# A change to a kernel

A Trainium2 kernel in raw Bass for eight cores. Each change is traced through the code before it is run; then its result is given, and at the end why.

## The inputs

The reference program's inputs, by name, type and shape, before any split over the cores:

~~~text
L0_attn_a_x: float32 [4, 512, 256]
L0_attn_a_qkv_w: float32 [16, 48]
L0_attn_a_conv_w0: float32 [8, 1, 3, 3]
L0_attn_a_conv_b0: float32 [8]
L0_attn_a_conv_w1: float32 [8, 1, 3, 3]
L0_attn_a_conv_b1: float32 [8]
L0_attn_a_proj_w: float32 [16, 16]
L0_attn_a_proj_b: float32 [16]
L0_attn_a_ln_w: float32 [16]
L0_attn_a_ln_b: float32 [16]
L0_attn_b_w_qkv: float32 [768, 256]
L0_attn_b_b_qkv: float32 [768]
L0_ffn_gate_W_packed: int32 [2048, 128]
L0_ffn_gate_scales: float32 [2048, 8]
L0_ffn_up_W_packed: int32 [2048, 128]
L0_ffn_up_scales: float32 [2048, 8]
L0_ffn_down_W_packed: int32 [256, 1024]
L0_ffn_down_scales: float32 [256, 64]
~~~

## The kernel

This version passes the check below. Parts that the changes do not touch are left out, as marked.

~~~python
from contextlib import ExitStack
import numpy as np
import concourse.bass as bass
from concourse import mybir
P = 128
CORES = 8
PAIR = 2
ROWS, D = 512, 256
RT = ROWS // P
OWN = ROWS // PAIR
QT = OWN // P
GRP = 32
OGRP = GRP // PAIR
KT = D // P
CH = 16
HCH = CH // 2
WIN = 8
HALVES = D // (WIN * CH)
WG = RT * HALVES
BLK = WIN * HCH
F = 2048
NCH = F // P
QB = 32
NH, HD = 16, 16
HG = P // HD
OW = 2 * HD + 1
CHUNK = 4
PR = 3
EPS = 1e-5
NEG = -1e30
X_EXP = 11
W_EXP = 12
I_EXP = -8
WB_EXP = 6
MAX_EXP = 8
MQK, MKQ = 2 * P, P // PAIR
C_ID = 0
C_MQK = C_ID + P
C_MKQ = C_MQK + MQK
C_COS = C_MKQ + MKQ
C_SIN = C_COS + ROWS
C_ALL = C_SIN + ROWS
QK_STRIP = {1: (0, 512), 0: (512, 256)}
KQ_STRIP = {3: (0, 64), 0: (64, 256), 1: (320, 192), 2: (512, 128)}
STRIPS = 640
PAD = MKQ
SIDE = PAD + STRIPS // 2
KEYS_OF = ({0: (0, P), 1: (1, 0)}, {0: (0, 2 * P), 1: (1, P), 2: (1, 2 * P), 3: (0, 0)})
PICKED = 4
MATRICES = ("gate", "up", "down")
QUARTERS = 4
PIECE = F // QUARTERS
PIECES = ((0, 0), (1, 0), (2, 0), (0, 1), (1, 1), (2, 1), (0, 2), (1, 2), (2, 2), (0, 3), (1, 3), (2, 3))
READY = {piece: n + 1 for n, piece in enumerate(PIECES)}
EARLY = 3
SIGNALS = """
# ... lines 57 to 74 left out
LASTING = """
x_taken x_rows_in attn_b_weights_in a_back0 a_back1 codes_in0 codes_in1 codes_in2 codes_decoded weight_f32_ready weight_hi_ready weight_lo_ready x_out_stored
""".split() + [f"scales_in{n}" for n in range(len(PIECES))]
def program(nc, x, x_rows, a_qkv_blocks, a_shifted_blocks, a_proj_blocks, a_taps, a_conv_bias, a_proj_w, a_rows,
# ... lines 79 to 82 left out
    ALU = mybir.AluOpType
    ACT = mybir.ActivationFunctionType
    AX = mybir.AxisListType
    ctx = ExitStack()
    with ctx:
        def sb(name, shape, dt=f32):
            return ctx.enter_context(nc.sbuf_tensor(name, shape, dt))
        s = {}
        for name in SIGNALS + LASTING:
            s[name] = ctx.enter_context(nc.semaphore(name))
# ... lines 93 to 112 left out
        wb_hi = sb("wb_hi", [P, KT, 5, NH * HD], f16)
        wb_lo = sb("wb_lo", [P, KT, 5, NH * HD], f16)
# ... lines 115 to 134 left out
        xh, xl = (row_memory[:, (6 + n) * ROWS:(7 + n) * ROWS].bitcast(f16).rearrange("p (k r) -> p k r", k=KT)
                  for n in range(2))
# ... lines 137 to 140 left out
        PRODUCTS = 2 * WG * WIN * WIN * HCH
        CODES_AT = PRODUCTS
        QKV_AT = CODES_AT + 3 * F + 3 * F // 4
        TEMPS_AT = QKV_AT + 2 * F
        arena = sb("arena", [P, TEMPS_AT + 3 * RT * D])
        arena_at = [0]
        def part(shape, dt=f32):
            n = int(np.prod(shape[1:]))
            size = n * mybir.dt.size(dt) // 4
            at = arena_at[0]
            arena_at[0] = at + size
            assert arena_at[0] <= TEMPS_AT + 3 * RT * D
            v = arena[0:shape[0], at:at + size]
            if dt != f32:
                v = v.bitcast(dt)
            names = "abcd"[:len(shape) - 1]
            if len(names) == 1:
                return v
            return v.rearrange(f"p ({' '.join(names)}) -> p {' '.join(names)}",
                               **{k: n for k, n in zip(names, shape[1:])})
        banks = ctx.enter_context(nc.psum_tensor("banks", [P, 8, 512], f32))
        def bank(i, n=1):
            return banks[:, i:i + n, :].rearrange("p a b -> p (a b)")
        def chain(eng, sem):
            count = [0]
            def link(ins):
                count[0] += 1
                ins.then_inc(sem, 1)
                eng.wait_ge(sem, count[0])
            return link
        def ln_gather(dve, link, tiles):
            for j in tiles:
                ins = nc.vector.bn_aggr(mv[:, j, :], stats[:, j, :])
            link(ins)
            here = slice(tiles[0], tiles[-1] + 1)
            nc.vector.tensor_scalar(veps[:, here], mv[:, here, 1], EPS, 2.0 ** (-2 * X_EXP), ALU.add, ALU.mult
                                    ).then_inc(s["var_ready"], 1)
        def ln_root(pool, tiles, n=0):
            pool.wait_ge(s["var_ready"], n + 1)
            here = slice(tiles[0], tiles[-1] + 1)
            nc.gpsimd.tensor_tensor(rstd[:, here], veps[:, here], half_neg[:, here], ALU.pow).then_inc(s["rstd_ready"], 1)
        def ln_apply(dve, src, tiles, n=0):
            dve.wait_ge(s["rstd_ready"], n + 1)
            for j in tiles:
                nc.vector.tensor_scalar(xn[:, j, :], src[:, j, :], mv[:, j, 0:1], rstd[:, j:j + 1],
                                        ALU.subtract, ALU.mult).then_inc(s["xn_ready"], 1)
        def keep_clock(o, count):
            for _ in range(count):
                nc.tensor.matmul(o, w_hi[0][:, F - P:F], w_hi[0][:, F - ROWS:F], start=True, stop=True)
        def turned_bank(n, kt):
            return bank((6, 4)[n] + kt)
        def transpose_rows(pe, columns, wait_products, parts):
            keep_clock(bank(0), wait_products)
            for n, tiles in enumerate(parts):
                for j in tiles:
                    pe.wait_ge(s["xn_ready"], j + 1)
                    for kt in range(KT):
                        ins = nc.tensor.transpose(turned_bank(n, kt)[:, j * P:(j + 1) * P], columns(xn[:, j, :], kt), ident)
                ins.then_inc(s["xt_ready"], 1)
                keep_clock(bank(0), 1)
# ... lines 201 to 217 left out
        R = 3
# ... lines 219 to 222 left out
        LAG = 2
# ... lines 224 to 242 left out
        def wb_piece(w, n):
            return w.rearrange("p k n -> p (k n)")[:, n * D * KT:(n + 1) * D * KT]
        wb_parts = [w[:].rearrange("p k w n -> p k (w n)") for w in (wb_hi, wb_lo)]
        def window_view(t, br, which=None):
            v = t[:, :, which, :] if which is not None else t.rearrange("p a b c -> p a (b c)")
            v = v.rearrange("p a (b c) -> p a b c", c=HCH)
            return v if br == 0 else v.rearrange("p a b c -> p b a c")
        def by_channel(br, g):
            if br:
                return tuple(qk_cols[:, w, g] for w in range(2))
            return tuple(qkv_rows[:, g, w, :].rearrange("p (c t) -> p c t", t=WIN) for w in range(2))
        def by_token(br, which):
            if br:
                return v_cols[:, :, which, :].rearrange("p a (t c) -> p t a c", c=HCH)
            return qkv_rows[:, :, 2 + which, :].rearrange("p g (t c) -> p g t c", c=HCH)
        BYTE_LOW = 0x0F0F0F0F
        FLOAT_BITS = -0x71FF7200
# ... lines 260 to 272 left out
        def decode_values(dve, n):
            m, c2 = PIECES[n]
            dve.wait_ge(s["codes_decoded"], n + 1)
            dve.wait_ge(s[f"scales_in{n}"], 16)
            if n >= 2:
                dve.wait_ge(s["weight_lo_ready"], n - 1)
            g = scale[m][:, c2 * PIECE:(c2 + 1) * PIECE].unsqueeze(1).broadcast_to([P, 2, PIECE])
            nc.vector.scalar_tensor_tensor(wf[n % 2][:].rearrange("p (e n) -> p e n", e=2), mag[n % 2][:],
                                           rpow2[:, m:m + 1], g, ALU.mult, ALU.mult
                                           ).then_inc(s["weight_f32_ready"], 1)
        def piece_of(w, n):
            m, c2 = PIECES[n]
            if m < 2:
                return w[m][:].rearrange("p (k f) -> p k f", k=KT)[:, :, c2 * PIECE:(c2 + 1) * PIECE]
            return w[m][:, 2 * c2 * PIECE:2 * (c2 + 1) * PIECE].rearrange("p (c e h) -> p e c h", e=2, h=D)
        def values_of(n):
            o = wf[n % 2][:].rearrange("p (e n) -> p e n", e=2)
            return o if PIECES[n][0] < 2 else o.rearrange("p e (c h) -> p e c h", h=D)
        def weight_hi(act, n):
            act.wait_ge(s["weight_f32_ready"], n + 1)
            nc.scalar.activation(piece_of(w_hi, n), values_of(n), ACT.Copy).then_inc(s["weight_hi_ready"], 1)
        def weight_lo(dve, n):
            dve.wait_ge(s["weight_hi_ready"], n + 1)
            nc.vector.tensor_tensor(piece_of(w_lo, n), values_of(n), piece_of(w_hi, n), ALU.subtract
                                    ).then_inc(s["weight_lo_ready"], 1)
        LATE_AT = dict(zip((0, 1, 3, 4, 5, 7, 8, 9, 11), range(EARLY, len(PIECES))))
        WB_AT, WB_PIECES = NCH - 6, 5
        HALVED = {0: (0, 1, 2, 3), 3: (2, 3)}
        def halved_by(stage, n):
            return sum(len(HALVED.get(t, ())) for t in range(stage)) + HALVED[stage].index(n) + 1
        def halve(dve, stage):
            for n in HALVED[stage]:
                dve.wait_ge(s["a_product"], WG * stage + 2 * n + 2)
                lower, upper = (prod[stage % 2][:, x * HCH // 2:(x + 1) * HCH // 2, 2 * n:2 * n + 2].rearrange(
                    "p c g b -> p c (g b)") for x in range(2))
                nc.vector.tensor_tensor(lower, lower, upper, ALU.add).then_inc(s["a_halved"], 1)
# ... lines 309 to 328 left out
        def add_attention(dve, n):
            dve.wait_ge(s["x_rows_in"], 16)
            dve.wait_ge(s[f"a_back{n}"], 16 * QT)
            for j in range(n * QT, (n + 1) * QT):
                nc.vector.tensor_tensor(X[:, j], X[:, j], a_back[:, j], ALU.add).then_inc(s["x_taken"], 1)
        def prepare():
            with nc.Block() as block:
                @block.sync
                def _(sp):
                    def load_scale(n):
                        m, c2 = PIECES[n]
                        cols = slice(c2 * PIECE, (c2 + 1) * PIECE)
                        sc = (gate_scale_t, up_scale_t, down_scale_t)[m]
                        sp.dma_start(scale[m][:, cols], sc[:, cols].unsqueeze(1).broadcast_to(
                            [D // QB, QB // 2, PIECE])).then_inc(s[f"scales_in{n}"], 16)
                    def attn_a(dst, src):
                        sp.dma_start(dst, src).then_inc(s["attn_a_weights_in"], 16)
# ... lines 346 to 383 left out
                @block.gpsimd
                def _(pool):
                    nc.gpsimd.memset(half_neg[:], -0.5).then_inc(s["constants_set"], 1)
                    nc.gpsimd.memset(zeros[:], 0.0).then_inc(s["constants_set"], 1)
                    nc.gpsimd.memset(ones[:], 1.0).then_inc(s["constants_set"], 1)
                    pool.wait_ge(s["constants_set"], 3)
                    for n in range(2):
                        pool.wait_ge(s["a_var_ready"], n + 1)
                        here = slice(n * QT, (n + 1) * QT)
                        nc.gpsimd.tensor_tensor(a_rstd[:, here], a_veps[:, here], half_neg[:, here], ALU.pow
                                                ).then_inc(s["a_rstd_ready"], 1)
                    pool.wait_ge(s["a_xt_ready"], 1)
                    pool.wait_ge(s["attn_a_weights_in"], 16 * 5)
                    xt3 = xna[:].rearrange("p j (t c) -> p (j t) c", c=CH)
                    nc.gpsimd.tensor_tensor(xt3, xt3, lb.unsqueeze(1).broadcast_to([P, RT * CH, CH]), ALU.add
                                            ).then_inc(s["a_xn_biased"], 1)
                @block.scalar
                def _(act):
# ... lines 402 to 412 left out
                    for kt in range(KT):
                        nc.scalar.copy(xta[:, kt, :], bank(6 + kt)).then_inc(s["a_xt_out"], 1)
                    for kt in range(KT):
                        nc.scalar.copy(xtp[:, :, kt].rearrange("p a (i r) -> p a i r", r=4),
# ... lines 417 to 565 left out
                def _(dve):
                    link = chain(dve, s["dve_chain"])
                    nc.vector.memset(w_hi[0][:, F - ROWS:F], 0.0).then_inc(s["clock_words_set"], 1)
                    def taps_of(br, tap):
                        return conv[:, br, tap, :].unsqueeze(1).broadcast_to([P, WIN, HCH])
# ... lines 571 to 601 left out
                    def scale_max_own():
                        dve.wait_ge(s["scale_max_turned"], 1)
                        link(nc.vector.tensor_reduce(smax_own[:], bank(4)[0:3, 0:P], AX.X, ALU.max))
                        nc.vector.tensor_scalar(smax_diag[:], ident[0:3, 0:3], smax_own[:, 0:1], None, ALU.mult
                                                ).then_inc(s["scale_max_spread"], 1)
                    def take_projected():
                        dve.wait_ge(s["conv_bias_projected"], 1)
                        nc.vector.tensor_tensor(pb_, pb_, bank(5)[:, 0:CH], ALU.add).then_inc(s["conv_bias_taken"], 1)
                        dve.wait_ge(s["scale_max_all"], 1)
                        nc.vector.tensor_scalar(gmax[:], bank(4)[:, P:P + 3], 1e-30, None, ALU.max
                                                ).then_inc(s["scale_max_taken"], 1)
# ... lines 613 to 626 left out
                    def scale_powers():
                        dve.wait_ge(s["scale_max_taken"], 1)
                        link(nc.vector.tensor_scalar(pow2[:].bitcast(i32), gmax[:].bitcast(i32), 0x7F800000, None,
                                                     ALU.bitwise_and))
                        link(nc.vector.reciprocal(rpow2[:], pow2[:]))
                        link(nc.vector.tensor_scalar(rpow2[:], rpow2[:], 2.0 ** (W_EXP + 14), None, ALU.mult))
                    def softmax(br):
                        s64 = score[br][:].rearrange("p g i j -> p (g i) j")
                        S = bank(br).rearrange("p (w j) -> p w j", j=WIN)
                        dve.wait_ge(s["a_summed"], 4 * (br + 1))
                        link(nc.vector.tensor_reduce(smx[br][:], S, AX.X, ALU.max))
                        nc.vector.tensor_tensor(s64, S, smx[br][:].unsqueeze(2).broadcast_to([P, WG * WIN, WIN]),
                                                ALU.subtract).then_inc(s["a_score_shifted"], 1)
                    def probabilities(br):
                        s64 = score[br][:].rearrange("p g i j -> p (g i) j")
                        r = rsum[br][:].rearrange("p g i -> p (g i)")
                        dve.wait_ge(s["a_exp_ready"], br + 1)
                        link(nc.vector.tensor_reduce(r, s64, AX.X, ALU.add))
                        link(nc.vector.reciprocal(r, r))
                        nc.vector.tensor_tensor(s64, s64, r.unsqueeze(2).broadcast_to([P, WG * WIN, WIN]), ALU.mult
                                                ).then_inc(s["a_prob_ready"], 1)
                        dve.wait_ge(s["a_prob_ready"], br + 1)
# ... lines 649 to 677 left out
                    TH = RT * CH // 2
                    full = [P, TH, CH]
                    def half_of(t, m):
                        return t[:, m * RT * D // 2:(m + 1) * RT * D // 2].rearrange("p (t c) -> p t c", c=CH)
# ... lines 682 to 722 left out
        def gate_bank(i):
            return bank((0, 1, 6)[i % 3])
        def up_bank(i):
            return bank((2, 3, 7)[i % 3])
        def feed_forward(last):
# ... lines 728 to 730 left out
            G = ROWS // rows
            NST = NCH // G
            per_bank = tiles // 2
            def down_tile(j):
                return bank(4 + j // per_bank)[:, j % per_bank * D:(j % per_bank + 1) * D]
            with nc.Block() as block:
                @block.sync
                def _(sp):
                    if not last:
                        sp.dma_start(wb32, b_qkv_t.rearrange("(k p) w n -> p k (w n)", p=P)
                                     ).then_inc(s["b_weights_f32_in"], 16)
                        sp.wait_ge(s["b_weights_f32_in"], 16)
                    if last:
                        sp.wait_ge(s["f_done"], tiles)
                        sp.dma_start(out.rearrange("(j p) w -> p j w", p=P), xn[:, 0:tiles]
                                     ).then_inc(s["x_out_stored"], 16)
                        sp.wait_ge(s["x_out_stored"], 16)
                @block.gpsimd
                def _(pool):
                    for n, these in enumerate(parts):
                        ln_root(pool, these, n)
                @block.scalar
                def _(act):
                    nc.scalar.activation(asked[:], half_neg[:, 0:1], ACT.Gelu_apprx_tanh
                                         ).then_inc(s["gelu_table_asked"], 1)
                    for n, these in enumerate(parts):
                        act.wait_ge(s["xt_ready"], n + 1)
                        cols = slice(these[0] * P, (these[-1] + 1) * P)
                        for kt in range(KT):
                            nc.scalar.copy(xh[:, kt, cols], turned_bank(n, kt)[:, cols]).then_inc(s["xt_evacuated"], 1)
                    def gelu(i):
                        act.wait_ge(s["gate_ready"], i + 1)
                        if i >= 2:
                            act.wait_ge(s["inter_ready"], i - 1)
                        nc.scalar.activation(gl[i % 2], gate_bank(i), ACT.Gelu_apprx_tanh, scale=c_ge[:, 0:1]
                                             ).then_inc(s["gelu_ready"], 1)
                    def inter_hi(i):
                        act.wait_ge(s["inter_ready"], i + 1)
                        if i >= R:
                            act.wait_ge(s["down_used"], i - R + 1)
                        nc.scalar.copy(ih[i % R], inter[i % R]).then_inc(s["inter_hi_ready"], 1)
                    for i in range(NST):
                        gelu(i)
# ... lines 774 to 845 left out
                def _(dve):
# ... lines 847 to 858 left out
                    for n, these in enumerate(parts):
                        cols = slice(these[0] * P, (these[-1] + 1) * P)
                        for kt in range(KT):
                            dve.wait_ge(s["xt_evacuated"], KT * n + kt + 1)
                            nc.vector.tensor_tensor(xl[:, kt, cols], turned_bank(n, kt)[:, cols], xh[:, kt, cols],
                                                    ALU.subtract).then_inc(s["xt_lo_ready"], 1)
                    def inter_lo(i):
                        dve.wait_ge(s["inter_hi_ready"], i + 1)
                        if i >= R:
                            dve.wait_ge(s["down_used"], i - R + 1)
                        nc.vector.tensor_tensor(il[i % R], inter[i % R], ih[i % R], ALU.subtract
                                                ).then_inc(s["inter_lo_ready"], 1)
# ... lines 871 to 905 left out
        ks = part([67, NH, ROWS], f16)
        va = part([P, RT, NH, OW + 1], f16)
        qf = part([P, 4, ROWS])
        rsin = part([P, 4, ROWS])
        rh = part([P, 4, ROWS], f16)
        rl = part([P, 4, ROWS], f16)
        def turn_bank(t, swap):
            return bank((0, 2, 6, 6)[t] + swap)
        def turn_of(t):
            return t // 2, 1 - t % 2
        def wide(which):
            return ROWS if which else OWN
        def by_core(v):
            return v.rearrange("p (o c k) -> p o c k", o=PAIR, k=OGRP)
        def in_order(v):
            return v.rearrange("p (c o k) -> p o c k", o=PAIR, k=OGRP)
        def own_rows(v):
            return v.rearrange("p (c o k) -> p o c k", o=PAIR, k=OGRP)[:, 0]
        vf = part([P, RT, NH, HD])
# ... lines 925 to 934 left out
        FILLED = {2: 4, 4: 2}
        LEAD = 4
        SHARED = 3
        PICK_ORDER = ((1, 0), (0, 0), (1, 1), (1, 2), (1, 3), (0, 2))
        def pick_bank(which, n):
            return bank(n) if which else bank(4 + n // 2)
        def max_bank(q):
            return bank(2) if q else bank(4)
        def score_base(n):
            return ring * (n % 2) if n < LEAD else 0
        def out_bank(c):
            return bank(6 + c % 2)[:, 0:QT * CHUNK * OW].rearrange("p (j n c) -> p j n c", j=QT, c=OW)
        def column_bank():
            return bank(4, 2)
        def attention_b():
            with nc.Block() as block:
                @block.sync
                def _(sp):
                    sp.dma_start(ks[64:67], ring_rows[0:3]).then_inc(s["b_max_row_in"], 16)
                    sp.dma_start(qs[64:65], ring_rows[3:4, :, 0:OWN]).then_inc(s["b_max_row_in"], 16)
                    def spill_out(t):
                        g, which = turn_of(t)
                        first = (PICKED, HG)[g]
                        rows = slice(HD * first % P, P)
                        for lo, src, ready in ((0, rh, "b_hi_ready"), (1, rl, "b_lo_ready")):
                            sp.wait_ge(s[ready], t + 1)
                            sp.dma_start(spill[which, first:HG * (g + 1), lo, :, 0:wide(which)],
                                         src[rows, t, 0:wide(which)]).then_inc(s[f"b_spilled{t}"], 16)
                    def stack(t):
                        g, which = turn_of(t)
                        heads = slice((PICKED, HG)[g], HG * (g + 1))
                        sp.wait_ge(s[f"b_spilled{t}"], 32)
                        stacked = s[f"b_stacked{g}"]
                        both = spill[which, heads, :, :, 0:wide(which)].rearrange("n l c r -> (l c) n r")
                        dst = (qs, ks)[which]
                        sp.dma_start(dst[0:2 * HD, heads, :], both).then_inc(stacked, 16)
                        if which:
                            sp.dma_start(dst[2 * HD:4 * HD, heads, :], both).then_inc(stacked, 16)
                        else:
                            for c, lo in ((2, 1), (3, 0)):
                                sp.dma_start(dst[HD * c:HD * c + HD, heads, :],
                                             spill[which, heads, lo, :, 0:wide(which)].rearrange("n c r -> c n r")
                                             ).then_inc(stacked, 16)
# ... lines 978 to 980 left out
                    stack(1)
                    def max_row(q):
                        max_in = s[f"b_max_in{q % 2}"]
                        if q >= 2:
                            sp.wait_ge(max_in, 32 * (q // 2))
                        for lo in range(2):
                            sp.wait_ge(s["b_max_lo"] if lo else s["b_max_hi"], q + 1)
                            sp.dma_start(qs[65 + lo:66 + lo, 2 * q:2 * q + 2, :].rearrange(
                                "o n (t r) -> o (n t) r", r=P), mxh[:, q % 2, lo, :]).then_inc(max_in, 16)
                    max_row(0)
                    spill_out(2)
                    max_row(1)
                    spill_out(3)
                    stack(2)
                    stack(3)
                    for q in range(2, NH // 2):
                        max_row(q)
                @block.gpsimd
                def _(pool):
                    ln_root(pool, range(RT))
                    nc.gpsimd.memset(va[:, :, :, 2 * HD:2 * HD + 1], 1.0).then_inc(s["b_heads_set"], 1)
                    nc.gpsimd.memset(padded[:, :, :, 0:PAD].rearrange("p n s c -> p (n s) c"), 0.0
                                     ).then_inc(s["b_pads_set"], 1)
                    pool.wait_ge(s["b_heads_set"], 1)
                    pool.wait_ge(s["b_pads_set"], 1)
                    for t in range(4):
                        if t == 2:
                            pool.wait_ge(s["b_vhi_ready"], 1)
                            nc.gpsimd.tensor_tensor(va[:, :, :, HD:2 * HD], vf, va[:, :, :, 0:HD], ALU.subtract
                                                    ).then_inc(s["b_vlo_ready"], 1)
                        w = wide(turn_of(t)[1])
                        pool.wait_ge(s["b_hi_ready"], t + 1)
                        nc.gpsimd.tensor_tensor(rl[:, t, 0:w], qf[:, t, 0:w], rh[:, t, 0:w], ALU.subtract
                                                ).then_inc(s["b_lo_ready"], 1)
                    for n in range(NH):
                        pool.wait_ge(s["b_phi_ready"], n + 1)
                        if n >= PR:
                            pool.wait_ge(s["b_av_done"], n - PR + 1)
                        mine = slice(0, 1 if n >= NH - SHARED else 2)
                        nc.gpsimd.tensor_tensor(pl[n % PR][:, mine], pt[n % PR][:, mine], ph[n % PR][:, mine], ALU.subtract
                                                ).then_inc(s["b_plo_ready"], 1)
                @block.scalar
                def _(act):
                    nc.scalar.activation(asked[:], half_neg[:, 0:1], ACT.Exp).then_inc(s["exp_table_asked"], 1)
                    act.wait_ge(s["xt_ready"], 1)
                    for kt in range(KT):
                        nc.scalar.copy(in_order(xh[:, kt, :]), by_core(bank(6 + kt))).then_inc(s["xt_evacuated"], 1)
                    def parts_hi(t):
                        w = wide(turn_of(t)[1])
                        act.wait_ge(s["b_rope_ready"], t + 1)
                        nc.scalar.copy(rh[:, t, 0:w], qf[:, t, 0:w]).then_inc(s["b_hi_ready"], 1)
                    def max_hi(q):
                        act.wait_ge(s["b_max_t_ready"], q + 1)
                        if q >= 2:
                            act.wait_ge(s[f"b_max_in{q % 2}"], 32 * (q // 2))
                        nc.scalar.activation(mxh[:, q % 2, 0, :], max_bank(q)[0:2 * QT, 0:P], ACT.Copy,
                                             scale=2.0 ** -MAX_EXP).then_inc(s["b_max_hi"], 1)
                    parts_hi(0)
                    parts_hi(1)
                    for k, (which, n) in enumerate(PICK_ORDER):
                        act.wait_ge(s["b_picked"], k + 1)
                        dst = ks[0:4 * HD, n] if which else qs[0:4 * HD, n:n + 2].rearrange("p n r -> p (n r)")
                        nc.scalar.copy(dst, pick_bank(which, n)[0:4 * HD]).then_inc(s["b_picked_out"], 1)
                    act.wait_ge(s["b_v_out"], 1)
                    act.wait_ge(s["b_heads_set"], 1)
                    nc.scalar.copy(va[:, :, :, 0:HD], vf).then_inc(s["b_vhi_ready"], 1)
                    max_hi(0)
                    def probabilities(n):
                        act.wait_ge(s["b_kq_ready"], n + 1)
                        if n >= PR:
                            act.wait_ge(s["b_plo_ready"], n - PR + 1)
                        nc.scalar.activation(pt[n % PR].rearrange("p s c -> p (s c)"), column_bank()[:, 0:STRIPS], ACT.Exp,
                                             scale=float(HD) ** -0.5).then_inc(s["b_exp_ready"], 1)
                    def probabilities_hi(n):
                        act.wait_ge(s["b_exp_ready"], n + 1)
                        if n >= PR:
                            act.wait_ge(s["b_av_done"], n - PR + 1)
                        nc.scalar.copy(ph[n % PR], pt[n % PR]).then_inc(s["b_phi_ready"], 1)
                    parts_hi(2)
                    probabilities(0)
                    probabilities_hi(0)
                    probabilities(1)
                    max_hi(1)
                    parts_hi(3)
                    probabilities_hi(1)
                    max_hi(2)
                    for n in range(2, steps):
                        if n < NH:
                            probabilities(n)
                            if n % 2 and (n + 1) // 2 + 1 < NH // 2:
                                max_hi((n + 1) // 2 + 1)
                            probabilities_hi(n)
                @block.tensor
                def _(pe):
                    transpose_rows(pe, lambda r, kt: r[:, kt * P:(kt + 1) * P], 8, [range(RT)])
                    def three(o, left, right, wait=False):
                        n = 0
                        for a, b_, ready in ((0, 0, "xt_evacuated"), (1, 0, None), (0, 1, "xt_lo_ready")):
                            for kt in range(KT):
                                if wait and ready:
                                    pe.wait_ge(s[ready], kt + 1)
                                ins = nc.tensor.matmul(o, left(a, kt), right(b_, kt),
                                                       start=n == 0, stop=n == 3 * KT - 1)
                                n += 1
                        return ins
                    def project(t, swaps=(0, 1)):
                        g, which = turn_of(t)
                        for swap in swaps:
                            three(turn_bank(t, swap)[:, 0:wide(which)],
                                  lambda a, kt: (wb_hi, wb_lo)[a][:, kt, 2 * which + swap, g * P:(g + 1) * P],
                                  lambda a, kt: (xh, xl)[a][:, kt, :] if which else own_rows((xh, xl)[a][:, kt, :]),
                                  wait=t == swap == 0).then_inc(s["b_qk_projected"], 1)
                    project(0)
                    project(1)
                    for j in range(RT):
                        ins = three(bank(6 + j // 2)[:, (j % 2) * D:(j % 2 + 1) * D],
                                    lambda a, kt: (xh, xl)[a][:, kt, j * P:(j + 1) * P],
                                    lambda a, kt: (wb_hi, wb_lo)[a][:, kt, 4, :])
                    ins.then_inc(s["b_v_ready"], 1)
                    for k, (which, n) in enumerate(PICK_ORDER):
                        pe.wait_ge(s["b_rope_sum"], 4 if which and n >= 2 else 2)
                        w = wide(which)
                        for m in range(1 if which else 2):
                            for lo, (src, ready) in enumerate(((rh, "b_hi_ready"), (rl, "b_lo_ready"))):
                                pe.wait_ge(s[ready], 1 if which else 2)
# ... lines 1106 to 1109 left out
                    def row_scores(n):
                        if n < PICKED:
                            pe.wait_ge(s["b_picked_out"], (3, 5, 6, 6)[n])
                        if n == PICKED:
                            pe.wait_ge(s["b_stacked0"], 16 * 5)
                        if n == HG:
                            pe.wait_ge(s["b_stacked1"], 16 * 5)
                        S = bank(score_base(n), ring)
                        for k, (t, (o, w)) in enumerate(QK_STRIP.items()):
                            if n >= 1 and (n >= LEAD or n % 2 == 0 or n == 3):
                                pe.wait_ge(s["b_max_taken"], QT * (n - 1 if n >= LEAD else n - 2) + k + 1)
                            nc.tensor.matmul(S[:, o:o + w], qs[0:65, n, t * P:(t + 1) * P], ks[0:65, n, 0:w],
                                             start=True, stop=False, skip_group_check=True)
                            nc.tensor.matmul(S[:, o + w - MQK:o + w], eye_bf, mask_qk,
                                             start=False, stop=True, skip_group_check=True
                                             ).then_inc(s["b_qk_ready"], 1)
                    def max_turn(q):
                        pe.wait_ge(s["b_max_taken"], 2 * QT * (q + 1))
                        if q >= 2:
                            pe.wait_ge(s["b_max_lo"], q)
                        nc.tensor.transpose(max_bank(q)[0:2 * QT, 0:P],
                                            nmax[:, 2 * QT * q:2 * QT * (q + 1)], ident
                                            ).then_inc(s["b_max_t_ready"], 1)
                    def column_scores(n):
                        if n:
                            pe.wait_ge(s["b_exp_ready"], n)
                        S = column_bank()
                        if n % 2 == 0:
                            pe.wait_ge(s[f"b_max_in{n // 2 % 2}"], 32 * (n // 4 + 1))
                        for t, (o, w) in KQ_STRIP.items():
                            nc.tensor.matmul(S[:, o:o + w], ks[0:67, n, t * P:(t + 1) * P],
                                             qs[0:67, n, t * MKQ:OWN], start=True, stop=False,
                                             skip_group_check=True)
                            ins = nc.tensor.matmul(S[:, o:o + MKQ], eye_bf, mask_kq,
                                                   start=False, stop=True, skip_group_check=True)
                        ins.then_inc(s["b_kq_ready"], 1)
                    def values(n):
                        if n == 0:
                            pe.wait_ge(s["b_rope_sum"], 8)
                            pe.wait_ge(s["b_pads_set"], 1)
                        if n % CHUNK == 0 and n >= 2 * CHUNK:
                            pe.wait_ge(s["b_o_read"], n // CHUNK - 1)
                        pe.wait_ge(s["b_plo_ready"], n + 1)
                        if n >= NH - SHARED:
                            pe.wait_ge(s["b_plo_shared"], n - (NH - SHARED) + 1)
                        for j in range(QT):
                            o = out_bank(n // CHUNK)[:, j, n % CHUNK]
                            for t, (side, at) in KEYS_OF[j].items():
                                for x, part_ in enumerate((ph_w, pl_w)):
                                    ins = nc.tensor.matmul(o, part_[n % PR][:, side, at:at + P], va[:, t, n, 0:OW],
                                                           start=t == 0 and x == 0,
                                                           stop=t == len(KEYS_OF[j]) - 1 and x == 1)
                        ins.then_inc(s["b_av_done"], 1)
                    pe.wait_ge(s["b_max_row_in"], 32)
                    row_scores(0)
                    row_scores(1)
                    pe.wait_ge(s["b_v_out"], 1)
                    project(2, (0,))
                    max_turn(0)
                    project(2, (1,))
                    row_scores(2)
                    row_scores(3)
                    column_scores(0)
                    pe.wait_ge(s["b_rope_sum"], 6)
                    project(3)
                    column_scores(1)
                    max_turn(1)
                    for n in range(steps):
                        if n == 0:
                            keep_clock(bank(3), 4)
                        if n in FILLED:
                            keep_clock(bank(3), FILLED[n])
                        if n % 2 == 0 and 2 <= n and n // 2 + 1 < NH // 2:
                            max_turn(n // 2 + 1)
                        if n % 2 and n + LEAD < NH:
                            row_scores(n + LEAD)
# ... lines 1186 to 1193 left out
                def _(dve):
                    link = chain(dve, s["dve_chain"])
                    ln_gather(dve, link, range(RT))
                    ln_apply(dve, X, range(RT))
                    for kt in range(KT):
                        dve.wait_ge(s["xt_evacuated"], kt + 1)
                        nc.vector.tensor_tensor(in_order(xl[:, kt, :]), by_core(bank(6 + kt)),
                                                in_order(xh[:, kt, :]), ALU.subtract
                                                ).then_inc(s["xt_lo_ready"], 1)
                    def rope(t):
                        g, which = turn_of(t)
                        w = wide(which)
                        for swap, (dst, table) in enumerate(((qf, cos_t), (rsin, sin_t))):
                            dve.wait_ge(s["b_qk_projected"], 2 * t + swap + 1)
                            o, src, tab = dst[:, t, 0:w], turn_bank(t, swap)[:, 0:w], table
                            if not which:
                                tab = own_rows(table)
                                o, src = (v.rearrange("p (c k) -> p c k", k=OGRP) for v in (o, src))
                            nc.vector.scalar_tensor_tensor(o, src, bqk[:, which, swap, g:g + 1], tab,
                                                           ALU.add, ALU.mult).then_inc(s["b_rope_sum"], 1)
                        dve.wait_ge(s["b_rope_sum"], 2 * t + 2)
                        nc.vector.tensor_tensor(qf[:, t, 0:w], qf[:, t, 0:w], rsin[:, t, 0:w], ALU.add
                                                ).then_inc(s["b_rope_ready"], 1)
                    def values_out():
                        dve.wait_ge(s["b_v_ready"], 1)
                        for j in range(RT):
                            ins = nc.vector.scalar_tensor_tensor(
                                vf[:, j],
                                bank(6 + j // 2)[:, (j % 2) * D:(j % 2 + 1) * D].rearrange(
                                    "p (n c) -> p n c", c=HD), 2.0 ** -(X_EXP + WB_EXP), bv[:], ALU.mult, ALU.add)
                        ins.then_inc(s["b_v_out"], 1)
                    rope(0)
                    rope(1)
                    values_out()
                    def maxima(n):
                        for k, (t, (o, w)) in enumerate(QK_STRIP.items()):
                            dve.wait_ge(s["b_qk_ready"], QT * n + k + 1)
                            nc.vector.tensor_reduce(nmax[:, QT * n + t:QT * n + t + 1],
                                                    bank(score_base(n), ring)[:, o:o + w], AX.X, ALU.max,
                                                    negate=True).then_inc(s["b_max_taken"], 1)
                    def max_lo(q):
                        dve.wait_ge(s["b_max_hi"], q + 1)
                        if q >= 2:
                            dve.wait_ge(s[f"b_max_in{q % 2}"], 32 * (q // 2))
                        nc.vector.scalar_tensor_tensor(mxh[:, q % 2, 1, :], max_bank(q)[0:2 * QT, 0:P], 2.0 ** -MAX_EXP,
                                                       mxh[:, q % 2, 0, :], ALU.mult, ALU.subtract
                                                       ).then_inc(s["b_max_lo"], 1)
                    def rows_out(c):
                        dve.wait_ge(s["b_av_done"], CHUNK * (c + 1))
                        T = out_bank(c)
                        link(nc.vector.reciprocal(rec[:], T[:, :, :, 2 * HD]))
                        both = T[:, :, :, 0:2 * HD].rearrange("p j n (x c) -> p (j n) c x", x=2)
                        nc.vector.tensor_reduce(osc[:].rearrange("p j n c -> p (j n) c"), both, AX.X, ALU.add
                                                ).then_inc(s["b_o_read"], 1)
                        dve.wait_ge(s["b_o_read"], c + 1)
                        link(nc.vector.tensor_tensor(osc[:], osc[:], rec[:].unsqueeze(3).broadcast_to([P, QT, CHUNK, HD]),
                                                     ALU.mult))
                        xo = X[:, 0:QT, c * CHUNK * HD:(c + 1) * CHUNK * HD].rearrange("p j (n c) -> p j n c", c=HD)
                        link(nc.vector.tensor_tensor(xo, xo, osc[:], ALU.add))
                    maxima(0)
                    maxima(1)
                    max_lo(0)
                    rope(2)
                    maxima(2)
                    maxima(3)
                    rope(3)
                    max_lo(1)
                    for n in range(steps):
                        if n + LEAD < NH:
                            maxima(n + LEAD)
                            if n % 2 and (n + 1) // 2 + 1 < NH // 2:
                                max_lo((n + 1) // 2 + 1)
                        if n in (CHUNK + 2, 2 * CHUNK + 2):
                            rows_out(n // CHUNK - 1)
                    rows_out(2)
                    for n in range(NH - SHARED, NH):
# ... lines 1270 to 1272 left out
                        nc.vector.tensor_tensor(pl[n % PR][:, mine], pt[n % PR][:, mine], ph[n % PR][:, mine],
                                                ALU.subtract).then_inc(s["b_plo_shared"], 1)
                    rows_out(3)
                    for j in range(QT):
# ... lines 1277 to 1301 left out
def head_picks():
    picks = np.zeros((P, PICKED, 2, 2, 4, HD), np.float16)
    d = np.arange(HD)
    for n in range(PICKED):
        for which, order in enumerate(((0, 1, 1, 0), (0, 1, 0, 1))):
            for c, lo in enumerate(order):
                picks[HD * n + d, n, which, lo, c, d] = 1
    return picks.reshape(P, -1)
def kernel(**inputs):
# ... lines 1311 to 1339 left out
    both = np.stack([bias[:, :, 0:2], np.roll(bias[:, :, 0:2], HD // 2, -1)])
# ... lines 1341 to 1345 left out
    def by_chunk(t):
        return t.T.reshape(-1, NCH // 2, P, 2).swapaxes(2, 3).reshape(-1, F)
    def by_pair(t, rows):
        return t.T.reshape(NCH // 2, rows, D).swapaxes(0, 1).reshape(rows, F)
    def low_bytes(t):
        t = np.ascontiguousarray(t.reshape(P, QUARTERS, 2, PIECE // 2).swapaxes(2, 3)).reshape(P, F)
        return np.ascontiguousarray(t.view(np.uint8).reshape(P, F, t.dtype.itemsize)[:, :, 0])
# ... lines 1353 to 1358 left out
    for core in range(CORES):
# ... lines 1360 to 1368 left out
    aps = [nc.dram_tensor(f"in_{n}", v.shape, mybir.dt.from_np(v.dtype), kind="ExternalInput").ap()
           for n, v in per_core[0].items()]
    scratch = nc.dram_tensor("scratch", (CH, ROWS * CH), mybir.dt.float32, kind="Internal").ap()
    spill = nc.dram_tensor("spill", (2, NH, 2, HD, ROWS), mybir.dt.float16, kind="Internal").ap()
    out = nc.dram_tensor("out_dram", (OWN, D), mybir.dt.float32, kind="ExternalOutput").ap()
# ... lines 1374 to 1380 left out
~~~

## The check

Each version is built for the chip and then run in the instruction-level simulator with its race detector on. The run must end, and the outputs must be finite and agree with the reference within bounds. A version can fail by a data race, a semaphore race, a deadlock, NaN or inf, wrong values, a read of memory that it has not written, or a refusal by the build. The simulator fills memory that was never written with NaN and refuses most reads of bytes that still belong to an earlier tile. The race detector takes semaphore waits and drains, with what follows from them, as order. Queue order serves between TensorE's matmuls and transposes, except in the row-tile case below; on another engine it does not order a compute instruction's write after an earlier compute instruction's read, whatever the distance. It also counts as data races, when nothing orders them, two engines on one PSUM bank and 32-partition quadrant, reads included; two matmuls from different row tiles of one tiling mode into one bank and quadrant; and two Pool instructions in which different Q7 cores both read or both write the same 16 partitions, the cores being counted from each operand's start partition. A wait on an engine's compute instruction covers its earlier compute instructions. Most reads of SBUF or PSUM bytes last written under another tensor's name are refused, padding included.

## Change 1, to the kernel above

~~~diff
--- before.py
+++ after.py
@@ -910,7 +910,9 @@
         rh = part([P, 4, ROWS], f16)
         rl = part([P, 4, ROWS], f16)
         def turn_bank(t, swap):
-            return bank((0, 2, 6, 6)[t] + swap)
+            if t == 3:
+                return bank(5)[:, swap * OWN:(swap + 1) * OWN]
+            return bank((0, 2, 6)[t] + swap)
         def turn_of(t):
             return t // 2, 1 - t % 2
         def wide(which):
@@ -987,11 +989,11 @@
                             sp.wait_ge(s["b_max_lo"] if lo else s["b_max_hi"], q + 1)
                             sp.dma_start(qs[65 + lo:66 + lo, 2 * q:2 * q + 2, :].rearrange(
                                 "o n (t r) -> o (n t) r", r=P), mxh[:, q % 2, lo, :]).then_inc(max_in, 16)
+                    spill_out(2)
                     max_row(0)
-                    spill_out(2)
-                    max_row(1)
                     spill_out(3)
                     stack(2)
+                    max_row(1)
                     stack(3)
                     for q in range(2, NH // 2):
                         max_row(q)
@@ -1004,15 +1006,15 @@
                     pool.wait_ge(s["b_heads_set"], 1)
                     pool.wait_ge(s["b_pads_set"], 1)
                     for t in range(4):
-                        if t == 2:
-                            pool.wait_ge(s["b_vhi_ready"], 1)
-                            nc.gpsimd.tensor_tensor(va[:, :, :, HD:2 * HD], vf, va[:, :, :, 0:HD], ALU.subtract
-                                                    ).then_inc(s["b_vlo_ready"], 1)
                         w = wide(turn_of(t)[1])
                         pool.wait_ge(s["b_hi_ready"], t + 1)
                         nc.gpsimd.tensor_tensor(rl[:, t, 0:w], qf[:, t, 0:w], rh[:, t, 0:w], ALU.subtract
                                                 ).then_inc(s["b_lo_ready"], 1)
                     for n in range(NH):
+                        if n == 1:
+                            pool.wait_ge(s["b_vhi_ready"], 1)
+                            nc.gpsimd.tensor_tensor(va[:, :, :, HD:2 * HD], vf, va[:, :, :, 0:HD], ALU.subtract
+                                                    ).then_inc(s["b_vlo_ready"], 1)
                         pool.wait_ge(s["b_phi_ready"], n + 1)
                         if n >= PR:
                             pool.wait_ge(s["b_av_done"], n - PR + 1)
@@ -1038,13 +1040,13 @@
                     parts_hi(0)
                     parts_hi(1)
                     for k, (which, n) in enumerate(PICK_ORDER):
+                        if k == len(PICK_ORDER) - 1:
+                            parts_hi(2)
                         act.wait_ge(s["b_picked"], k + 1)
                         dst = ks[0:4 * HD, n] if which else qs[0:4 * HD, n:n + 2].rearrange("p n r -> p (n r)")
                         nc.scalar.copy(dst, pick_bank(which, n)[0:4 * HD]).then_inc(s["b_picked_out"], 1)
-                    act.wait_ge(s["b_v_out"], 1)
-                    act.wait_ge(s["b_heads_set"], 1)
-                    nc.scalar.copy(va[:, :, :, 0:HD], vf).then_inc(s["b_vhi_ready"], 1)
                     max_hi(0)
+                    parts_hi(3)
                     def probabilities(n):
                         act.wait_ge(s["b_kq_ready"], n + 1)
                         if n >= PR:
@@ -1056,12 +1058,13 @@
                         if n >= PR:
                             act.wait_ge(s["b_av_done"], n - PR + 1)
                         nc.scalar.copy(ph[n % PR], pt[n % PR]).then_inc(s["b_phi_ready"], 1)
-                    parts_hi(2)
                     probabilities(0)
+                    max_hi(1)
                     probabilities_hi(0)
                     probabilities(1)
-                    max_hi(1)
-                    parts_hi(3)
+                    act.wait_ge(s["b_v_out"], 1)
+                    act.wait_ge(s["b_heads_set"], 1)
+                    nc.scalar.copy(va[:, :, :, 0:HD], vf).then_inc(s["b_vhi_ready"], 1)
                     probabilities_hi(1)
                     max_hi(2)
                     for n in range(2, steps):
@@ -1092,11 +1095,11 @@
                                   wait=t == swap == 0).then_inc(s["b_qk_projected"], 1)
                     project(0)
                     project(1)
-                    for j in range(RT):
-                        ins = three(bank(6 + j // 2)[:, (j % 2) * D:(j % 2 + 1) * D],
-                                    lambda a, kt: (xh, xl)[a][:, kt, j * P:(j + 1) * P],
-                                    lambda a, kt: (wb_hi, wb_lo)[a][:, kt, 4, :])
-                    ins.then_inc(s["b_v_ready"], 1)
+                    project(2)
+                    def project_values(j):
+                        three(bank(6 + j // 2)[:, (j % 2) * D:(j % 2 + 1) * D],
+                              lambda a, kt: (xh, xl)[a][:, kt, j * P:(j + 1) * P],
+                              lambda a, kt: (wb_hi, wb_lo)[a][:, kt, 4, :]).then_inc(s["b_v_ready"], 1)
                     for k, (which, n) in enumerate(PICK_ORDER):
                         pe.wait_ge(s["b_rope_sum"], 4 if which and n >= 2 else 2)
                         w = wide(which)
@@ -1145,7 +1148,8 @@
                         ins.then_inc(s["b_kq_ready"], 1)
                     def values(n):
                         if n == 0:
-                            pe.wait_ge(s["b_rope_sum"], 8)
+                            pe.wait_ge(s["b_v_out"], 1)
+                            pe.wait_ge(s["b_vlo_ready"], 1)
                             pe.wait_ge(s["b_pads_set"], 1)
                         if n % CHUNK == 0 and n >= 2 * CHUNK:
                             pe.wait_ge(s["b_o_read"], n // CHUNK - 1)
@@ -1163,20 +1167,22 @@
                     pe.wait_ge(s["b_max_row_in"], 32)
                     row_scores(0)
                     row_scores(1)
-                    pe.wait_ge(s["b_v_out"], 1)
-                    project(2, (0,))
+                    pe.wait_ge(s["b_picked_out"], len(PICK_ORDER))
+                    project(3)
                     max_turn(0)
-                    project(2, (1,))
                     row_scores(2)
                     row_scores(3)
+                    pe.wait_ge(s["b_rope_sum"], 6)
+                    for j in range(3):
+                        project_values(j)
+                    pe.wait_ge(s["b_rope_sum"], 8)
                     column_scores(0)
-                    pe.wait_ge(s["b_rope_sum"], 6)
-                    project(3)
+                    project_values(3)
+                    max_turn(1)
                     column_scores(1)
-                    max_turn(1)
                     for n in range(steps):
                         if n == 0:
-                            keep_clock(bank(3), 4)
+                            keep_clock(bank(3), 2)
                         if n in FILLED:
                             keep_clock(bank(3), FILLED[n])
                         if n % 2 == 0 and 2 <= n and n // 2 + 1 < NH // 2:
@@ -1200,7 +1206,7 @@
                         nc.vector.tensor_tensor(in_order(xl[:, kt, :]), by_core(bank(6 + kt)),
                                                 in_order(xh[:, kt, :]), ALU.subtract
                                                 ).then_inc(s["xt_lo_ready"], 1)
-                    def rope(t):
+                    def rope_sums(t):
                         g, which = turn_of(t)
                         w = wide(which)
                         for swap, (dst, table) in enumerate(((qf, cos_t), (rsin, sin_t))):
@@ -1211,20 +1217,23 @@
                                 o, src = (v.rearrange("p (c k) -> p c k", k=OGRP) for v in (o, src))
                             nc.vector.scalar_tensor_tensor(o, src, bqk[:, which, swap, g:g + 1], tab,
                                                            ALU.add, ALU.mult).then_inc(s["b_rope_sum"], 1)
+                    def rope_add(t):
+                        w = wide(turn_of(t)[1])
                         dve.wait_ge(s["b_rope_sum"], 2 * t + 2)
                         nc.vector.tensor_tensor(qf[:, t, 0:w], qf[:, t, 0:w], rsin[:, t, 0:w], ALU.add
                                                 ).then_inc(s["b_rope_ready"], 1)
-                    def values_out():
-                        dve.wait_ge(s["b_v_ready"], 1)
-                        for j in range(RT):
+                    def values_out(tiles):
+                        for j in tiles:
+                            dve.wait_ge(s["b_v_ready"], j + 1)
                             ins = nc.vector.scalar_tensor_tensor(
                                 vf[:, j],
                                 bank(6 + j // 2)[:, (j % 2) * D:(j % 2 + 1) * D].rearrange(
                                     "p (n c) -> p n c", c=HD), 2.0 ** -(X_EXP + WB_EXP), bv[:], ALU.mult, ALU.add)
-                        ins.then_inc(s["b_v_out"], 1)
-                    rope(0)
-                    rope(1)
-                    values_out()
+                        if tiles[-1] == RT - 1:
+                            ins.then_inc(s["b_v_out"], 1)
+                    for t in range(3):
+                        rope_sums(t)
+                        rope_add(t)
                     def maxima(n):
                         for k, (t, (o, w)) in enumerate(QK_STRIP.items()):
                             dve.wait_ge(s["b_qk_ready"], QT * n + k + 1)
@@ -1252,12 +1261,14 @@
                         link(nc.vector.tensor_tensor(xo, xo, osc[:], ALU.add))
                     maxima(0)
                     maxima(1)
+                    rope_sums(3)
                     max_lo(0)
-                    rope(2)
+                    rope_add(3)
                     maxima(2)
                     maxima(3)
-                    rope(3)
+                    values_out(range(3))
                     max_lo(1)
+                    values_out(range(3, RT))
                     for n in range(steps):
                         if n + LEAD < NH:
                             maxima(n + LEAD)
~~~

### Trace

1. Hunks in order.
- `turn_bank`: turn 3 moves from banks 6 and 7 to two 256-column halves of bank 5.
- SP: `spill_out(2)` goes before `max_row(0)`, and `max_row(1)` goes after `stack(2)`.
- Pool: the `va` low-part subtract (`b_vlo_ready`) moves from t == 2 to n == 1.
- ACT: `parts_hi(2)` goes before the last pick, `parts_hi(3)` after `max_hi(0)`, `max_hi(1)` after `probabilities(0)`, and the `va` high copy after `probabilities(1)`.
- PE: `project(2)` follows `project(1)`. `project_values(j)` increments `b_v_ready` once per j, so 4 in all.
- PE `values(0)`: waits on `b_v_out` and `b_vlo_ready` instead of `b_rope_sum` 8.
- PE main order: `project(3)` after six picks, values 0 to 2 after `b_rope_sum` 6, `column_scores(0)` after 8, then value 3; the clock filler drops from 4 to 2.
- DVE: `rope` is split into sums and add; `values_out` takes tiles and waits `j + 1`; the order is changed to match.

2. Shapes of turn 3. `turn_of(3)` is (1, 0), so `which` is 0 and `wide` is 256. The two swaps take columns 0:256 and 256:512 of bank 5, both on all 128 partitions. Each is 1 KiB, so each matmul stays in one 2 KiB bank. `own_rows` gives 256 columns and `rope_sums` rearranges the 256-wide source by 16, so the shapes are legal.

3. Is bank 5 free before `project(3)`? Its earlier user is pick (0, 2), since `pick_bank(0, 2)` is `bank(4 + 1)`. ACT copies it as the sixth pick. `pe.wait_ge(s["b_picked_out"], len(PICK_ORDER))` requires 6, so that copy has finished. After it, `column_scores(0)` writes banks 4 and 5 behind `b_rope_sum` 8, so both DVE reads of turn 3 have finished. Entry and exit are closed.

4. Within turn 3: may DVE read one half while PE writes the other? `project` runs `for swap in swaps` and each `three(...)` ends in `.then_inc(s["b_qk_projected"], 1)`. Turns 0 to 2 give 6. Swap 0 of turn 3 brings 7, swap 1 brings 8. Between the two PE has no wait: `wait=t == swap == 0` is false.

DVE in `rope_sums(3)` does `dve.wait_ge(s["b_qk_projected"], 2 * t + swap + 1)`, which is 7 for swap 0, then reads bank 5 columns 0:256. PE may at that moment run the six matmuls of swap 1 into bank 5 columns 256:512, on the same four quadrants.

5. Does another wait order that pair? Before `rope_sums(3)` DVE runs `maxima(0)` and `maxima(1)`, whose last wait is `b_qk_ready` 4. Those increments come from `row_scores(0)` and `row_scores(1)`, which PE issues ahead of `project(3)`, so they say nothing of swap 1. In the other direction, PE's only waits just before are the `b_max_taken` ones and `b_picked_out` 6, which do not follow from the DVE read. The read of swap 0 and the write of swap 1 are therefore unordered.

The Trainium skill's page "PSUM — Partial Sum Buffer" says that TensorE writing and VectorE reading one bank and quadrant together collide, even at disjoint columns, and that guarding must be by bank and quadrant. In the old code swap 0 and swap 1 had separate banks through `+ swap`, so a count per swap was enough there; here it is not.

6. The same question for the values. `project_values(0)` and `(1)` both write bank 6: `bank(6 + j // 2)`. Each increments `b_v_ready`. `values_out(range(3))` waits 1 for j = 0 and reads bank 6 columns 0:256, while PE may be writing columns 256:512 for j = 1. DVE's preceding waits reach `b_qk_ready` 8 from `row_scores(3)`, issued before the values. PE issues j = 1 with no wait after j = 0. This is a second unordered pair.

For j = 2 and j = 3, bank 7: PE waits `b_rope_sum` 8 and the `b_max_in0` count before `column_scores(0)`, but neither covers the DVE read of j = 2, which follows `maxima(3)`. PE's write of j = 3 and that read are unordered as well. The old code used one increment after all four tiles.

7. Could the run stop earlier in a deadlock? Follow the chain.
- `project(2)` lets DVE do `rope_add(2)`, so ACT's `parts_hi(2)` completes before its sixth pick and `b_picked_out` reaches 6.
- `project(3)` then lets DVE reach `rope_ready` 4; `max_turn(0)` needs `b_max_taken` 4 from `maxima(1)`, which DVE does before `rope_sums(3)`.
- SP's `spill_out(2)` needs `b_hi_ready` and `b_lo_ready` 3, and Pool no longer stops at `b_vhi_ready` there.
- `max_row(0)` gives `b_max_in0` 32, `column_scores(0)` follows, then `probabilities(0)`.
- `max_turn(1)` needs `b_max_taken` 8 from `maxima(3)`, ahead of `values_out`. `max_hi(1)` and `max_lo(1)` follow, then tile 3 and `b_v_out`, then ACT's `va` copy, then Pool's subtract at n == 1 after the subtract of head 0.
- `values(0)` waits on all of those, none of which needs `values(0)`; `PR` is 3, so the first `b_av_done` wait is at n = 3.

No cycle shows. The pick matmuls and the PE tail are partly left out, but nothing printed closes a loop.

8. Other banks. `project(2)` writes banks 6 and 7, last read by ACT and DVE as transposes; `project(0)` waited on `xt_lo_ready` up to 2, which covers the DVE reads, and on `xt_evacuated` for the ACT ones. The values reuse 6 and 7 after `b_rope_sum` 6. `max_turn(0)` writes bank 4 after pick (0, 0) was copied, and `column_scores(0)` overwrites it only after `b_max_in0` 32, which follows `b_max_hi` and `b_max_lo`. `max_turn(1)` uses bank 2 after `maxima(3)`.

9. Operands and data. `va` low parts are written by Pool before `values(0)` through `b_vlo_ready`. `vf` is complete for ACT by `b_v_out`, whose increment sits on DVE's last tile and covers the earlier ones. New count waits on `b_v_ready` have one in-order incrementer, PE, so no semaphore race appears.

10. Weighing. The first fault met is DVE reading turn 3's swap 0 in bank 5 against PE writing swap 1 there, and the shared banks 6 and 7 repeat it. The lack of order holds on every schedule, though actual overlap depends on timing. The sums in finite arithmetic would be right otherwise. The forecast is a data race by a PSUM bank conflict.

Verdict before the run: it fails with a data race (chance of passing: 5 in 100).

### Result

The version failed with a data race.

~~~text
PsumBankConflict: PSUM bank conflict (core 0): DVE READ(banks) and the earlier PE WRITE(banks) both use PSUM bank 5, partitions 0-31, and nothing orders them: the earlier instruction is PE instruction #720 and engine DVE is only synchronized with PE instructions through #714.
Prior Instruction I-2114 :  PE Matmult out=[dt.float32@banks_set+2816:[[4096, 128], [1, 256]]] in=[dt.float16@row_memory_set+7680:[[8192, 128], [32, 16], [1, 16]], dt.float16@wb_hi_set+1664:[[2560, 128], [1, 128]]] start_tensor_calc=False stop_tensor_calc=True tile_size=(128, 128) tile_position=(0, 0)  update:S[b_qk_projected]++1
Current Instruction I-2676 : DVE TensorScalarPtr wait:S[b_qk_projected]>=7 out=[dt.float32@arena_set+8768:[[23040, 128], [1, 256]]] in=[dt.float32@banks_set+2560:[[4096, 128], [1, 256]], dt.float32@bqk_set+1:[[8, 128], [1, 1]], dt.float32@con_set+448:[[1472, 128], [32, 16], [1, 16]]] op0=AluOpType.add reverse0=False op1=AluOpType.mult reverse1=False apply_transpose=False is_tensor_scalar_addr=False is_scalar_tensor_tensor=True is_tensor_tensor_scan=False negate_second_output=False  update:S[b_rope_sum]++1
~~~

## Trying a fix

Step 4 found it: I-2114 (PE #720) ends swap 1 at banks_set+2816, while I-2676 reads +2560 after count 7, which covers PE only through #714. Step 6 names the same slip for the values. The cure tried here is to make each first read of a shared bank wait for the last write of the two outputs packed into it.

~~~diff
--- before.py
+++ after.py
@@ -1211,5 +1211,5 @@
                         w = wide(which)
                         for swap, (dst, table) in enumerate(((qf, cos_t), (rsin, sin_t))):
-                            dve.wait_ge(s["b_qk_projected"], 2 * t + swap + 1)
+                            dve.wait_ge(s["b_qk_projected"], 2 * t + (2 if t == 3 else swap + 1))
                             o, src, tab = dst[:, t, 0:w], turn_bank(t, swap)[:, 0:w], table
                             if not which:
@@ -1225,5 +1225,5 @@
                     def values_out(tiles):
                         for j in tiles:
-                            dve.wait_ge(s["b_v_ready"], j + 1)
+                            dve.wait_ge(s["b_v_ready"], 2 * (j // 2) + 2)
                             ins = nc.vector.scalar_tensor_tensor(
                                 vf[:, j],
@@ -1267,7 +1267,7 @@
                     maxima(2)
                     maxima(3)
-                    values_out(range(3))
+                    values_out(range(2))
                     max_lo(1)
-                    values_out(range(3, RT))
+                    values_out(range(2, RT))
                     for n in range(steps):
                         if n + LEAD < NH:
~~~

Turn 3 is read only at count 8, and banks 6 and 7 only at value counts 2 and 4, so each bank's writes are complete. PE reaches those counts without needing the delayed reads: `column_scores(0)` needs the sums and `max_lo(0)`, both earlier on DVE, and `max_turn(1)` needs only maxima. No count total changes. The remaining risk is a second fault in the left-out loop lines, which the first conflict could have hidden. Chance of passing: 85 in 100.

The patched version passed the check.

The run confirms that the patched order passes; it was not run on a chip. The patch cures the fault: each shared bank's writes finish before its first read. It gives up the overlap of turn 3's swap 0 read with swap 1's matmuls, and of value reads with the same bank's later tile. Tile 2's read moves behind `max_lo(1)`, so that part of the change is lost. The two cures were not tested apart.

## Why change 1 failed

The deciding rule is by bank and 32-partition quadrant, not by address; the PSUM skill page states it. A count per output orders an output's own write before its read, but not the next output's write into the same bank.

The base kernel gave the swaps banks 6 and 7 through `+ swap`, and its values had one increment after all four tiles.

A chip would be harmed if the accesses overlap: the page reports an error and mostly wrong data for colliding reads.

The trace in hindsight. Steps 4 and 5 decided it.

One statement is false. Step 5: "PE's only waits just before are the `b_max_taken` ones and `b_picked_out` 6". `row_scores(0)` and `row_scores(1)` take no `b_max_taken` wait, since the condition fails for n = 0 and n = 1. The waits there are `b_max_row_in` 32 and `b_picked_out` 3, 5 and 6. The conclusion stands.

The message confirms the bank 5 pair only. Step 6's value pairs follow from the printed code and no run reported them; the patched version closes them too. Step 7's no-cycle claim rests partly on left-out PE lines. The patched version ran to its end with the same PE order, in line with that claim.

To carry over. When a change packs two matmul outputs that had separate PSUM banks into one bank and share a 32-partition quadrant there, check for each VectorE or ScalarE access to that bank and quadrant that it waits for every matmul issued into them before it, and that PE waits for the access before a later one, because disjoint columns and a count per output do not separate them.
